# A change to a kernel

A Trainium2 kernel in raw Bass. Each change is traced through the code before it is run; then its result is given, and at the end why.

## The inputs

From the reference program:

~~~python
kernel_name = 'mk_gnn_preln_d1_gnn_r16_8da1f6'
~~~

The reference program's inputs, by name, type and shape:

~~~text
x: float32 [6250, 64]
src: int32 [206250]
dst: int32 [206250]
edge_attr_64: float32 [206250, 64]
L0_gnn_enc_node_w: float32 [64, 64]
L0_gnn_enc_node_b: float32 [64]
L0_gnn_enc_edge_w: float32 [64, 64]
L0_gnn_enc_edge_b: float32 [64]
L0_gnn_ln_g: float32 [4, 64]
L0_gnn_ln_b: float32 [4, 64]
L0_gnn_mlp1_w: float32 [4, 64, 128]
L0_gnn_mlp1_b: float32 [4, 128]
L0_gnn_mlp_ln_g: float32 [4, 128]
L0_gnn_mlp_ln_b: float32 [4, 128]
L0_gnn_mlp2_w: float32 [4, 128, 64]
L0_gnn_mlp2_b: float32 [4, 64]
L0_gnn_t: float32 [4]
~~~

## The kernel

This version passes the check below. Parts that the changes do not touch are left out, as marked.

~~~python
from contextlib import ExitStack
import numpy as np
import concourse.bass as bass
from concourse import mybir
from concourse.alu_op_type import AluOpType as ALU
FP32 = mybir.dt.float32
BF16 = mybir.dt.bfloat16
I32 = mybir.dt.int32
ACT = mybir.ActivationFunctionType
AX = mybir.AxisListType
EPS_MSG = 1e-07
# ... lines 12 to 21 stand in the diff
        self.mid = edges // 2
        self.b_tile = (self.mid - 64) // 128
# ... lines 24 to 31 left out
        assert self.ns_lo >= 128 * (self.pairs - 1) and self.ns_hi + self.NP < nodes + 128
        self.RP = 2 * self.NP + 128
# ... lines 34 to 45 stand in the diff
        self.SP = max(self.S)
        self.voff = [sum(self.V[:d]) for d in range(self.ND + 1)]
        self.units = [(0,)] + [(d, d + 1) for d in range(1, self.ND, 2)]
        self.where = {d: (u, i) for u, ds in enumerate(self.units) for i, d in enumerate(ds)}
        self.RT = self.NN + 1
        self.TC = -(--(-edges // 128) // 127)
        self.CH = 128 * self.TC
# ... lines 53 to 58 stand in the diff
               ("b", 128), ("g1", 1), ("bb1", 1), ("t", 1), ("flip", 1), ("move", 1)):
    PACK[_n] = (_at, _at + _w)
    _at += _w
PACK_COLS = _at
# ... lines 63 to 69 stand in the diff
    _at += _w
CONST_COLS = _at
KEEP_COLS = CONST["wn"][0]
class Count:
    def __init__(self, sem):
        self.sem, self.n = sem, 0
    def __call__(self, ins, by=1):
        ins.then_inc(self.sem, by)
        self.n += by
        return self.n
class Landed:
    def __init__(self, sem):
        self.sem, self.n = sem, 0
    def __call__(self, ins):
        ins.then_inc(self.sem, 16)
        self.n += 16
        return self.sem, self.n
def scratch(nc, S, T):
    def dram(name, shape, dt=FP32):
        T[name] = nc.dram_tensor(name, shape, dt, kind="Internal").ap()
    dram("tbl", [2 * S.RP, 64])
    dram("slotd", [128 * S.CH, 1], I32)
    dram("ovd", [128 * S.CH, 1])
    dram("srt", [S.NN, 4])
# ... lines 94 to 100 stand in the diff
    ND, G = S.ND, S.G
    top = ExitStack()
    def sb(name, shape, dt=FP32, ctx=None):
        return (ctx or top).enter_context(nc.sbuf_tensor(name, shape, dt))
    with top:
        sems = [top.enter_context(nc.semaphore(f"m{i}")) for i in range(56)]
        assert [s.num for s in sems] == list(range(sems[0].num, sems[0].num + len(sems)))
        names = iter(sems)
        pe_s, ve_s, ae_s = (next(names) for _ in range(3))
        ld_s = [next(names) for _ in range(8)]
        st_s = [next(names) for _ in range(8)]
        pk_s, io_s, x_s, e_s, o_s = (next(names) for _ in range(5))
        gq_s = [next(names) for _ in range(16)]
        def fresh():
            return Count(pe_s), Count(ve_s), Count(ae_s)
        def clear_all():
            nc.all_engine_barrier()
            GP.dma_reset(range(gq_s[0].num, gq_s[-1].num + 1))
            GP.sem_clear(range(sems[0].num, sems[-1].num + 1))
            nc.all_engine_barrier()
        def vwait(value):
            VE.wait_ge(ve_s, value)
        def awaits(engine, *tokens):
            for token in tokens:
                engine.wait_ge(*token)
        bank = [top.enter_context(nc.psum_tensor(f"bank{i}", [128, 512], FP32)) for i in range(8)]
# ... lines 127 to 129 left out
        ident, iota, be, prow, base, full, iota1, we = (
# ... lines 131 to 133 left out
        zpw = sb("zpw", [128, ND, 96])
        zp = zpw[:, :, :].bitcast(BF16)
        srt = sb("srt_t", [128, ND, 4])
# ... lines 137 to 169 left out
        def straight(steps):
            while True:
                try:
                    next(steps)
                except StopIteration as e:
                    return e.value
# ... lines 176 to 194 left out
        def encode_edges(P, A, ctx, begin):
            ea = sb("ea_in", [128, 4, 1024], FP32, ctx)
            es = sb("es_out", [128, 4, 1024], FP32, ctx)
            ea_l = [Landed(s) for s in st_s[0:4]]
            es_l = [Landed(s) for s in gq_s[0:4]]
            k_enc, k_ev, ea_at, es_at = {}, {}, {}, {}
            def load(b):
                if b >= 4:
                    SP.wait_ge(pe_s, k_enc[b - 4])
                ea_at[b] = ea_l[b % 4](SP.dma_start(
                    ea[:, b % 4, :], T["ea2"][:, 1024 * b:1024 * b + 1024]))
            for b in range(3):
                load(b)
            yield
            for b in range(S.SB):
                if b + 3 < S.SB:
                    load(b + 3)
                awaits(PE, ea_at[b])
                if b >= 2:
                    PE.wait_ge(ae_s, k_ev[b - 2])
                else:
                    awaits(PE, *begin())
                for q in range(8):
                    k = PE.matmul(
                        bank[2 * (b % 2) + q // 4][:, 128 * (q % 4):128 * (q % 4) + 128],
                        ea[:, b % 4, 128 * q:128 * q + 128], we, start=True, stop=True)
                k_enc[b] = P(k)
                AE.wait_ge(pe_s, k_enc[b])
                if b >= 4:
                    awaits(AE, es_at[b - 4])
                for q in (0, 1):
                    k_ev[b] = A(AE.copy(es[:, b % 4, 512 * q:512 * q + 512],
                                        bank[2 * (b % 2) + q][:, :]))
                AE.wait_ge(ae_s, k_ev[b])
                es_at[b] = es_l[b % 4](AE.dma_start(
                    T["enc"][2048 * b:2048 * b + 2048, :].rearrange("(p t) f -> p (t f)", t=16),
                    es[:, b % 4, :]))
                yield
            return [es_at[b] for b in range(S.SB - 4, S.SB)]
        def prepare():
            P, V, A = fresh()
            W = S.CH + 128
            with ExitStack() as pc:
# ... lines 238 to 260 stand in the diff
                sq = sb("sq", [128, 2, 512], FP32, pc)
                n2 = 2 * S.pairs
                mu = sb("mu", [128, 4, n2], FP32, pc)
                mui = sb("mui", [128, n2], I32, pc)
                one = sb("one", [128, 128], FP32, pc)
# ... lines 266 to 270 left out
                ni = sb("ni", [128, 3, ND], I32, pc)
# ... lines 272 to 274 left out
                tmp = sb("tmp", [128, ND], FP32, pc)
                ext = sb("ext", [128, 1], FP32, pc)
                d_l, m_l, s_l, c_l, x_l, t_l, r_l = (Landed(s) for s in ld_s[0:7])
                rw_l = [Landed(s) for s in gq_s[4:8]]
                ov_l, srt_l = Landed(gq_s[10]), Landed(gq_s[11])
                z_l, w_l = Landed(st_s[5]), Landed(st_s[6])
# ... lines 281 to 284 left out
                got_s = s_l(SP.dma_start(sc[:, :], bass.AP(T["sl2"].tensor, 0,
                                                           [[S.CH, 128], [1, W]])))
                c_l(AE.dma_start(cst[:, :], T["cst"][:, KEEP_COLS:CONST_COLS]))
                got_c = c_l(AE.dma_start(keep[:, :], T["cst"][:, 0:KEEP_COLS]))
# ... lines 289 to 294 stand in the diff
                for _ in range(24):
                    PE.matmul(bank[7][:, 0:128], one[:, :], one[:, :], start=True, stop=True)
                awaits(PE, got_c, got_x)
                groups = [(g, min(4, S.pairs - g)) for g in range(0, S.pairs, 4)]
                k_q, k_v, k_p, k_m = {}, {}, {}, {}
                def variances(i):
                    g, n = groups[i]
                    PE.wait_ge(ae_s, k_q[i])
# ... lines 303 to 315 left out
                for i, (g, n) in enumerate(groups):
                    c0, w = 128 * g, 128 * n
                    if i >= 2:
                        PE.wait_ge(ae_s, k_q[i - 2])
# ... lines 320 to 323 left out
                    AE.wait_ge(pe_s, k)
                    if i >= 2:
                        AE.wait_ge(pe_s, k_v[i - 2])
# ... lines 327 to 333 stand in the diff
                awaits(VE, got_m, got_c)
                k_junk = {}
# ... lines 336 to 344 left out
                GP.wait_ge(ve_s, k)
                row_at, k_row = {}, {}
                def fetch_rows(d):
                    if d >= 4:
                        GP.wait_ge(ve_s, k_row[d - 4])
# ... lines 350 to 352 left out
                def count_rows():
# ... lines 354 to 357 left out
                    for d in range(ND):
                        awaits(VE, row_at[d])
# ... lines 360 to 370 left out
                awaits(VE, got_s, got_d)
# ... lines 372 to 384 left out
                N = S.CH + 64
# ... lines 386 to 407 left out
                k_rp = V(VE.scalar_tensor_tensor(rp, cf, 512.0, rl, ALU.mult, ALU.add))
                PE.wait_ge(ve_s, k_rp)
# ... lines 410 to 415 stand in the diff
                k = V(VE.tensor_reduce(ext[:, :], same[:, :], AX.X, ALU.min))
                vwait(k)
                V(VE.tensor_scalar(bad[:, 0:1], ext[:, :], 0.0, None, ALU.is_lt))
# ... lines 419 to 424 left out
                vwait(k)
                k_eight = V(VE.tensor_copy(eight, sh[:, 0:N]))
# ... lines 427 to 433 stand in the diff
                                                ALU.mult, ALU.add))
                    vwait(k)
                    k = V(VE.scalar_tensor_tensor(eq[:, 1, :], run[:, 0:N], 1.0, eq[:, 0, :],
                                                  ALU.is_equal, ALU.mult))
                    vwait(k)
# ... lines 439 to 445 stand in the diff
                vwait(k)
                k = V(VE.tensor_tensor(cell[:, 64:W], cell[:, 64:W], eight, ALU.add))
                k = V(VE.tensor_tensor_scan(run[:, 0:N], same[:, :], dup[:, :], 0.0,
# ... lines 449 to 455 stand in the diff
                k = V(VE.tensor_tensor(same[:, :], same[:, :], dup[:, :], ALU.mult))
                vwait(k)
# ... lines 458 to 461 left out
                k = V(VE.scalar_tensor_tensor(sh[:, 0:S.CH], sc[:, 128:W], 128.0,
                                              same[:, 64:N], ALU.mult, ALU.add))
# ... lines 464 to 482 stand in the diff
                k = straight(rsqrt_steps(V, mu[:, 0, :], mu[:, 1, :], mu[:, 2, :], mu[:, 3, :],
                                         mui[:, :], k))
                vwait(k)
                for i, (g, n) in enumerate(groups):
                    encode(i)
                    VE.wait_ge(pe_s, k_p[i])
# ... lines 489 to 493 left out
                vwait(k_m[len(groups) - 1])
                k_zo = V(VE.tensor_tensor(zo[:, :, :], zs[:, :, :], nb[:, None, :].broadcast_to(
                    [128, S.pairs, 128]), ALU.add))
                k_zz = V(VE.tensor_tensor(zs[:, :, :], zs[:, :, :], c["bn"][:, None, :]
                                          .broadcast_to([128, S.pairs, 128]), ALU.add))
# ... lines 499 to 505 left out
                for lo in (0, S.RT):
                    z_at = z_l(SP.dma_start(T["ztab"][lo:lo + 1, :], zrow[:, :]))
                vwait(k_zo)
                for j0, s in ((0, 0), (1, 1)):
                    n, at = S.pairs - j0, S.pairs * s
# ... lines 511 to 520 left out
                for lo in (1, S.RT + 1):
                    z_at = z_l(SP.dma_start(T["ztab"][lo:lo + S.NN, 64:160].rearrange(
                        "(b p) c -> p b c", p=128), zpw[:, :, :]))
                vwait(k_deg)
                V(VE.tensor_copy(oneb[:, :], one[:, :]))
                V(VE.tensor_copy(lowb[:, :], c["lower"]))
                NB = 64 * ND
                flat = key[:, :, :].rearrange("p a b -> p (a b)")[:, 0:NB]
# ... lines 529 to 538 stand in the diff
                vwait(k)
                k = V(VE.tensor_tensor(ov, ov, tmp[:, :], ALU.mult))
# ... lines 541 to 545 left out
                for i, a in enumerate(range(0, NB, 512)):
                    w = min(512, NB - a)
                    if i >= 2:
                        PE.wait_ge(ae_s, k_b[i - 2])
# ... lines 550 to 554 left out
                    AE.wait_ge(pe_s, k)
                    k_b[i] = A(AE.copy(before[:, a:a + w], bank[4 + i % 2][:, 0:w]))
                    VE.wait_ge(pe_s, k)
# ... lines 558 to 564 left out
                VE.wait_ge(ae_s, k_b[len(k_b) - 1])
# ... lines 566 to 575 left out
                GP.wait_ge(ve_s, k)
# ... lines 577 to 580 left out
                awaits(SP, srt_at)
                got_r = r_l(SP.dma_start(srt[:, :, :], T["srt"].rearrange("(d p) c -> p d c",
                                                                          p=128)))
                awaits(VE, got_r, got_t)
# ... lines 585 to 599 left out
                VE.wait_ge(pe_s, k)
                k = V(VE.tensor_reduce(tot[:, 0:1], bank[4][:, 0:5], AX.X, ALU.add))
                vwait(k)
# ... lines 603 to 609 stand in the diff
            with ExitStack() as fc:
                z = sb("z", [128, S.pairs, 128], FP32, fc)
                npd = sb("npd", [128, ND], FP32, fc)
                wri = sb("wri", [128, ND], I32, fc)
                dci = sb("dci", [128, ND], I32, fc)
                outi = sb("outi", [128, ND], I32, fc)
                ovi = sb("ovi", [128, S.voff[-1]], I32, fc)
# ... lines 617 to 619 left out
                VE.memset(h[:, :, :], 0.0).then_inc(e_s, 1)
                VE.wait_ge(e_s, 1)
                VE.sem_clear(e_s)
# ... lines 623 to 633 left out
                with nc.Fori(0, S.L - 1) as i:
                    layer(i, "mid", layer_args)
# ... lines 636 to 642 stand in the diff
            assert max(KP) <= 128 and max(MP) <= 128
            rpi = sb("rpi", [128, ND], I32, yc)
            cmb = sb("cmb", [128, 2, 2, 64], I32, yc)
# ... lines 646 to 649 left out
            edge = sb("edge", [128, 2, 64 * max(KP + MP)], FP32, yc)
# ... lines 651 to 654 left out
            code = sb("code", [128, 2, 128], FP32, yc)
            lct = sb("lct", [128, S.first], BF16, yc)
            lcf = sb("lcf", [128, G - S.first], FP32, yc)
            cbf = sb("cbf", [128, 2, 512], FP32, yc)
            idb = sb("idb", [128, 128], BF16, yc)
            cb = sb("cb", [128, 4, 512], BF16, yc)
# ... lines 661 to 666 stand in the diff
            V(VE.tensor_tensor(npd[:, :], full, srt[:, :, 1], ALU.subtract))
# ... lines 668 to 677 stand in the diff
            def fetch(u):
                for i, d in enumerate(units[u]):
                    if u >= 2:
                        GP.wait_ge(ve_s, k["kc"][u - 2])
# ... lines 682 to 684 left out
                if u >= 2:
                    awaits(GP, at["cell"][u - 2])
# ... lines 687 to 694 left out
            def fill(work, to, *waits):
                m = n_fill[0]
                n_fill[0] += 1
                if m >= 4:
                    PE.wait_ge(ae_s, k["ev"][m - 4])
                q, src = work(bank[4 + m % 4])
                q = P(q)
                AE.wait_ge(pe_s, q)
# ... lines 703 to 706 left out
            def turn_codes(u):
                kk, n = K[u], M[u]
                awaits(VE, at["cmb"][u])
                for i, d in enumerate(units[u]):
# ... lines 711 to 717 left out
                    if u:
                        VE.wait_ge(pe_s, k["turned"])
# ... lines 720 to 733 left out
            def turn_edges(u):
                awaits(PE, at["edge"][u])
# ... lines 736 to 746 left out
            def spread(u):
                kp, mp = KP[u], MP[u]
                VE.wait_ge(ae_s, k["kct"][u])
                for a in range(0, 128, 7):
# ... lines 751 to 753 left out
                    if g >= 3:
                        VE.wait_ge(pe_s, k["put"][g - 3])
# ... lines 756 to 760 left out
                    if a == 0:
                        PE.wait_ge(ae_s, k["byk"])
# ... lines 763 to 772 left out
            def turn_back(u):
                mp = MP[u]
                PE.wait_ge(ae_s, k["bys"])
# ... lines 776 to 791 left out
                SP.wait_ge(ae_s, q)
                for i, d in enumerate(units[u]):
                    a = 64 * M[u] * i
# ... lines 795 to 848 stand in the diff
                elif wide == 2:
                    to = to.rearrange("p (a t i) -> p a t i", t=2, i=128)
                    for t in (0, 1):
                        q = V(VE.tensor_scalar(
                            to[:, :, t, :], wave.rearrange("p (a i) -> p a i", i=128),
                            prow[:, t:t + 1], None, ALU.is_equal))
                else:
                    for j in range(len(four)):
                        q = V(VE.tensor_tensor(
                            to[:, 1024 * j:1024 * j + 1024].rearrange("p (t i) -> p t i", i=128),
# ... lines 859 to 864 stand in the diff
                    for steps in list(two):
                        try:
                            next(steps)
# ... lines 868 to 885 stand in the diff
                        both.append(turn_edges(u + 1))
# ... lines 887 to 898 stand in the diff
            (z, h, npd, wri, dci, outi, ovi, xb, gb, mx, top_x, cm, ds, nt, zb, zr) = args
            final = tag == "last"
            P, V, A = fresh()
            lc = ExitStack()
            with lc:
# ... lines 904 to 906 left out
                oh = sb("oh_" + tag, [128, 2, 128 * S.ones[-1]], BF16, lc)
                xg = zr if final else None
                gps = bank[0:4]
                both, NA, NB = bank[4:6], bank[6], bank[7]
# ... lines 911 to 919 left out
                at = {n: {} for n in ("x", "oh", "g", "xg")}
# ... lines 921 to 938 left out
                def load_oh(d):
                    if d >= 2:
                        SP.wait_ge(pe_s, k["pass"][d - 2])
# ... lines 942 to 944 left out
                def gathers(d):
                    if d >= 2:
                        GP.wait_ge(ve_s, k["over"][d - 2])
# ... lines 948 to 952 left out
                def passes(d, j):
                    if j == 0:
                        awaits(PE, at["oh"][d])
# ... lines 956 to 971 left out
                def add(d, j):
                    if j == 0:
                        awaits(VE, at["x"][d])
                    VE.wait_ge(pe_s, k["pass"][d, j])
                    lo, hi = 8 * j, min(G, 8 * j + 8)
                    x = x_of(d, lo, hi)
                    k["add"][d] = V(VE.tensor_tensor(x, gps[j % n_gp][:, 0:64 * (hi - lo)], x,
                                                     ALU.add))
# ... lines 980 to 982 left out
                def over(d):
                    awaits(VE, at["g"][d], at["x"][d])
                    x = x_of(d, G, S.S[d])
                    k["over"][d] = V(VE.tensor_tensor(x, gb[d % 2][:, 0:64 * S.V[d]], x, ALU.add))
                def most(d):
                    n, src = S.S[d], xb[d % 2]
                    q = max(k["over"][d], k["add"][d])
                    if d >= 2:
                        VE.wait_ge(ae_s, k["cm"][d - 2])
# ... lines 992 to 1007 left out
                def sub(d, i):
# ... lines 1009 to 1011 left out
                    if n >= n_ep:
                        VE.wait_ge(pe_s, k["sums"][ring_user[n - n_ep]])
# ... lines 1014 to 1023 left out
                def mul(d, i):
                    a, b = slices(d)[i]
                    r = ring(d, i)
                    VE.wait_ge(ae_s, k["exp"][d, i])
# ... lines 1028 to 1041 left out
                def fold(d):
                    u, i = S.where[d]
                    VE.wait_ge(pe_s, k["sums"][d, len(slices(d)) - 1])
# ... lines 1045 to 1051 left out
                def node_unit(u):
# ... lines 1053 to 1151 left out
                    parts = zb[:, r, :, 64:160].bitcast(BF16)
# ... lines 1153 to 1167 left out
                now = {"unit": None, "part": None}
                def steps(n, last):
                    for _ in range(n):
                        if now["unit"] and now["part"] != last:
                            part = next(now["unit"], "end")
# ... lines 1173 to 1192 left out
                row0 = (S.L - 1) % 2 * S.RT + 1 if final else (number % 2) * S.RT + 1
# ... lines 1194 to 1251 left out
        def general_layers(gs):
            NP, NT = S.NP, S.NT
# ... lines 1254 to 1263 left out
            we, wn, bn, cen, ms = (gcst[:, slice(*CONST[n])] for n in ("we", "wn", "bn", "cen",
# ... lines 1265 to 1274 left out
            P, V, A = fresh()
            with ExitStack() as pc:
# ... lines 1277 to 1283 left out
                zo = sb("gzo", [128, 4, 128], FP32, pc)
# ... lines 1285 to 1367 left out
            def node_pair(j, cnt, row0, n_io):
                P, V, A = cnt
# ... lines 1370 to 1448 left out
            def general():
                with ExitStack() as gc:
# ... lines 1451 to 1469 left out
                    def one_tile(sweep, s, t):
                        P, V, A = fresh()
# ... lines 1472 to 1506 left out
                        def col(tile, i):
# ... lines 1508 to 1532 left out
            last = S.pairs - 1
            out_parts = [(0, 1)] + ([(1, last)] if last > 1 else []) + [(last, last + 1)]
            ov = h[:, :, :].rearrange("p j (s f) -> p j s f", s=2)
# ... lines 1536 to 1551 left out
            with nc.Fori(0, S.L) as number:
                SP.dma_start(pack[:, :], T["pack"][bass.ds(number, 1), :, :].rearrange(
                    "a p c -> (a p) c")).then_inc(pk_s, 16)
                row0 = ((number + 1) % 2) * S.RP
                nodes = {}
                P, V, A = fresh()
# ... lines 1558 to 1578 left out
def lay_out(S, a):
    N, E, NP, NT = S.N, S.E, S.NP, S.NT
# ... lines 1581 to 1621 left out
    part = np.arange(128, dtype=f32)[:, None]
# ... lines 1623 to 1652 left out
def kernel(**inputs):
# ... lines 1654 to 1656 left out
    S = Shapes(a["x"].shape[0], a["src"].shape[0], a["L0_gnn_t"].shape[0])
    laid = lay_out(S, a)
    nc = bacc.Bacc("TRN2", target_bir_lowering=False, num_devices=1)
    T = {k: nc.dram_tensor("in_" + k, list(v.shape), mybir.dt.from_np(v.dtype),
                           kind="ExternalInput").ap() for k, v in laid.items()}
    T["out"] = nc.dram_tensor("out_0", [S.front + S.NN, 64], FP32, kind="ExternalOutput").ap()
# ... lines 1663 to 1666 left out
~~~

## The check

Each version is built for the chip and then run in the instruction-level simulator with its race detector on. The run must end, and the outputs must be finite and agree with the reference within bounds. A version can fail by a data race, a semaphore race, a deadlock, NaN or inf, wrong values, a read of memory that it has not written, or a refusal by the build. The simulator fills memory that was never written with NaN and refuses most reads of bytes that still belong to an earlier tile.

## Change 1, to the kernel above

~~~diff
--- before.py
+++ after.py
@@ -12,10 +12,11 @@
 LN_EPS = 1e-05
 NEG = -3.0e38
 RSQRT_SEED = 0x5F3759DF
-OVER = (35, 20, 18, 17, 17, 16, 15, 15, 14, 14, 13, 13, 13, 12, 12, 12, 12, 11, 11, 11, 11, 10,
-        10, 10, 10, 10, 9, 9, 9, 9, 8, 8, 8, 8, 8, 7, 7, 7, 7, 6, 6, 6, 6, 5, 5, 5, 4, 4, 3)
+OVER = (39, 22, 20, 19, 18, 18, 17, 16, 16, 16, 15, 15, 15, 14, 14, 14, 13, 13, 13, 13, 12, 12, 12,
+        12, 11, 11, 11, 11, 11, 10, 10, 10, 10, 9, 9, 9, 9, 8, 8, 8, 8, 7, 7, 7, 6, 6, 5, 5, 4)
 OH_PARTS = 8
-EDGES = (64,) + (56,) * 6 + (48,) * 18 + (45,) * 5 + (42,) * 19
+EDGES = (64,) + (54,) * 2 + (50,) * 2 + (48,) * 4 + (46,) * 8 + (44,) * 8 + (42,) * 8 + (40,) * 16
+SCATTERED = 16
 class Shapes:
     def __init__(self, nodes, edges, layers):
         self.N, self.E, self.L = nodes, edges, layers
@@ -34,12 +35,12 @@
         self.ND = -(-nodes // 128)
         self.NN = 128 * self.ND
         assert self.ND == len(OVER) == len(EDGES) == 2 * self.pairs - 1
-        self.first = 1 + self.ND // 2
+        self.first, self.eight = 1 + self.ND // 2, 3
         self.groups = [(0, 1)] + [(b, 2) for b in range(1, self.ND, 2)]
-        self.groups += [(b, 8) for b in range(1, self.ND, 8)]
+        self.groups += [(b, 8) for b in range(8 * self.eight - 7, self.ND, 8)]
         self.G = len(self.groups)
         self.ones = [sum(n for _, n in self.groups[:s]) for s in range(self.G + 1)]
-        assert self.ND % 8 == 1 and self.G == 31
+        assert self.ND % 8 == 1 and self.G == 29
         self.V = OVER
         self.K = EDGES
         self.S = [self.G + v for v in self.V]
@@ -53,6 +54,8 @@
         self.NC = -(-edges // 512)
         self.SB = -(-(edges + 64) // 2048)
         self.at = [128 * sum(self.S[:d]) for d in range(self.ND + 1)]
+        self.put = list(range(self.ND - SCATTERED, self.ND))
+        assert SCATTERED % 2 == 0 and len({self.K[d] for d in self.put}) == 1
 PACK = {}
 _at = 0
 for _n, _w in (("w1", 256), ("w2", 64), ("b1", 256), ("b2", 128), ("g", 128),
@@ -63,7 +66,7 @@
 CONST = {}
 _at = 0
 for _n, _w in (("ident", 128), ("iota", 128), ("be", 128), ("prow", 8),
-               ("base", 31), ("full", 49), ("iota1", 128), ("we", 128), ("wn", 128), ("bn", 128), ("cen", 128),
+               ("base", 29), ("full", 49), ("iota1", 128), ("we", 128), ("wn", 128), ("bn", 128), ("cen", 128),
                ("ms", 2), ("lower", 128), ("shift", 128), ("wrap", 128), ("node", 49),
                ("bins", 64), ("most_v", 49), ("most_k", 49), ("real", 49)):
     CONST[_n] = (_at, _at + _w)
@@ -94,7 +97,7 @@
     dram("zraw", [S.NN, 64])
     dram("ztab", [2 * S.RT, 160])
     dram("enc", [2048 * S.SB, 64])
-    dram("ecell", [S.at[-1], 64])
+    dram("ecell", [S.at[-1] + 128, 64])
     dram("ohd", [S.ND, OH_PARTS, 128, 128 * S.ones[-1] // OH_PARTS], BF16)
 def build(nc, S, T):
     PE, VE, AE, GP, SP = nc.tensor, nc.vector, nc.scalar, nc.gpsimd, nc.sync
@@ -238,23 +241,24 @@
                 cst = sb("cst", [128, CONST_COLS - KEEP_COLS], FP32, pc)
                 c = {n: cst[:, a - KEEP_COLS:b - KEEP_COLS] for n, (a, b) in CONST.items()
                      if a >= KEEP_COLS}
-                dc = sb("dc", [128, W], I32, pc)
-                sc = sb("sc", [128, W], I32, pc)
+                ints = sb("ints", [128, 2, W], I32, pc)
+                floats = sb("floats", [128, 2, W], FP32, pc)
+                dc, sc = ints[:, 0, :], ints[:, 1, :]
+                cell, run = floats[:, 0, :], floats[:, 1, :]
                 sh = sb("sh", [128, W], I32, pc)
-                cell = sb("cell", [128, W], FP32, pc)
                 key = sb("key", [128, 2, W], BF16, pc)
                 eq = sb("eq", [128, 2, S.CH + 64], BF16, pc)
                 dup = sb("dup", [128, S.CH + 64], BF16, pc)
                 same = sb("same", [128, S.CH + 64], FP32, pc)
-                run = sb("run", [128, W], FP32, pc)
                 smp = sb("smp", [128, S.NC], I32, pc)
                 rw = sb("rw", [128, 4, 576], I32, pc)
                 junk = sb("junk", [128, 3, 576], BF16, pc)
+                clr = sb("clr", [128, 64 * S.S[S.put[0]]], FP32, pc)
                 tin = sb("tin", [128, S.L], FP32, pc)
                 xt = sb("xt", [128, S.NP], FP32, pc)
                 zs = sb("zs", [128, S.pairs, 128], FP32, pc)
                 zo = sb("zo", [128, S.pairs, 128], FP32, pc)
-                sh2 = run[:, :].bitcast(I32)
+                sh2 = run.bitcast(I32)
                 eight, win = key[:, 0, 0:S.CH + 64], key[:, 1, 0:S.CH + 64]
                 xr = zo[:, :, :].rearrange("p j c -> p (j c)")
                 rest = sb("rest", [128, S.pairs, 64], FP32, pc)
@@ -289,6 +293,7 @@
                 got_x = x_l(AE.dma_start(xt[:, :], T["xt2"]))
                 got_t = t_l(AE.dma_start(tin[:, :], bass.AP(T["t"].tensor, 0,
                                                             [[0, 128], [1, S.L]])))
+                GP.memset(clr[:, :], 0.0).then_inc(e_s, 1)
                 k_one = V(VE.memset(one[:, :], 1.0))
                 V(VE.memset(zrow[:, :], 0.0))
                 PE.wait_ge(ve_s, k_one)
@@ -327,7 +332,9 @@
                     A(AE.activation(sq[:, i % 2, 0:w], bank[i % 2][:, 0:w], ACT.Square))
                     k_q[i] = A(AE.activation(xr[:, c0:c0 + w], bank[i % 2][:, 0:w], ACT.Relu))
                 variances(len(groups) - 1)
-                encoded = straight(encode_edges(P, A, pc, lambda: [(ae_s, k_q[len(groups) - 1])]))
+                encoding = encode_edges(P, A, pc, lambda: [(ae_s, k_q[len(groups) - 1])])
+                for _ in range(1 + 3 * S.SB // 4):
+                    next(encoding)
                 nodes = c["node"]
                 cf, rl, rp, rend, deg, ov, rank = (nod[:, i, 0:ND] for i in range(7))
                 V(VE.memset(nod[:, 2, ND:ND + 1], float(S.E)))
@@ -410,6 +417,13 @@
                 PE.matmul(bank[4][:, 0:ND], c["shift"], nod[:, 2, 0:ND], start=True, stop=False)
                 k_sh = P(PE.matmul(bank[4][:, 0:ND], c["wrap"], nod[:, 2, 1:ND + 1],
                                    start=False, stop=True))
+                VE.wait_ge(pe_s, k_sh)
+                k_re = V(VE.tensor_copy(rend, bank[4][:, 0:ND]))
+                k_e = V(VE.tensor_scalar(tmp[:, :], bank[4][:, 0:ND], -1.0, 0.0, ALU.add, ALU.max))
+                vwait(k_e)
+                k_oi = V(VE.tensor_copy(ni[:, 1, :], tmp[:, :]))
+                k_deg = V(VE.tensor_tensor(deg, rend, rp, ALU.subtract))
+                encoded = straight(encoding)
                 k_same = V(VE.tensor_tensor(same[:, :], dc[:, 64:W], dc[:, 63:W - 1],
                                             ALU.subtract))
                 vwait(k_same)
@@ -427,7 +441,7 @@
                 k_win = V(VE.memset(win, 0.0))
                 for j in range(S.G - S.first):
                     vwait(max(k_eight, k_win))
-                    k = V(VE.scalar_tensor_tensor(eq[:, 0, :], eight, j + 1.0, dup[:, :],
+                    k = V(VE.scalar_tensor_tensor(eq[:, 0, :], eight, float(S.eight + j), dup[:, :],
                                                   ALU.is_equal, ALU.mult))
                     vwait(max(k, k_same))
                     k = V(VE.tensor_tensor_scan(run[:, 0:N], same[:, :], eq[:, 0, :], 0.0,
@@ -439,7 +453,7 @@
                     k_win = V(VE.tensor_tensor(win, win, eq[:, 1, :], ALU.add))
                 vwait(k_win)
                 V(VE.tensor_tensor(dup[:, :], dup[:, :], win, ALU.subtract))
-                k = V(VE.scalar_tensor_tensor(eight, eight, S.first - 1.0, cell[:, 64:W],
+                k = V(VE.scalar_tensor_tensor(eight, eight, float(S.first - S.eight), cell[:, 64:W],
                                               ALU.add, ALU.subtract))
                 vwait(k)
                 k = V(VE.tensor_tensor(eight, eight, win, ALU.mult))
@@ -449,7 +463,14 @@
                                             ALU.mult, ALU.add))
                 vwait(k)
                 SP.wait_ge(ve_s, k)
-                w_l(SP.dma_start(T["ovd"].rearrange("(p c) o -> p (c o)", p=128), run[:, 64:N]))
+                v_at = Landed(st_s[7])(SP.dma_start(T["ovd"].rearrange("(p c) o -> p (c o)", p=128),
+                                                    run[:, 64:N]))
+                GP.wait_ge(ve_s, k_oi)
+                awaits(GP, v_at)
+                for d in range(ND):
+                    ov_at = ov_l(GP.indirect_dma_start(
+                        ov[:, d:d + 1], None, T["ovd"],
+                        bass.IndirectOffsetOnAxis(ap=ni[:, 1, d:d + 1], axis=0)))
                 k = V(VE.scalar_tensor_tensor(same[:, :], run[:, 0:N], float(G - 1), cell[:, 64:W],
                                               ALU.add, ALU.subtract))
                 vwait(k)
@@ -464,19 +485,10 @@
                 SP.wait_ge(ve_s, k)
                 w_at = w_l(SP.dma_start(T["slotd"].rearrange("(p c) o -> p (c o)", p=128),
                                         sh[:, 0:S.CH]))
-                VE.wait_ge(pe_s, k_sh)
-                k_re = V(VE.tensor_copy(rend, bank[4][:, 0:ND]))
-                k_e = V(VE.tensor_scalar(tmp[:, :], bank[4][:, 0:ND], -1.0, 0.0, ALU.add, ALU.max))
-                vwait(k_e)
-                k_oi = V(VE.tensor_copy(ni[:, 1, :], tmp[:, :]))
-                vwait(k_oi)
-                k_deg = V(VE.tensor_tensor(deg, rend, rp, ALU.subtract))
-                GP.wait_ge(ve_s, k_oi)
-                awaits(GP, w_at)
-                for d in range(ND):
-                    ov_at = ov_l(GP.indirect_dma_start(
-                        ov[:, d:d + 1], None, T["ovd"],
-                        bass.IndirectOffsetOnAxis(ap=ni[:, 1, d:d + 1], axis=0)))
+                SP.wait_ge(e_s, 1)
+                for d in S.put:
+                    c_at = r_l(SP.dma_start(T["ecell"][S.at[d]:S.at[d + 1], :].rearrange(
+                        "(p s) f -> p (s f)", p=128), clr[:, 0:64 * S.S[d]]))
                 V(VE.tensor_tensor(nb[:, :], c["bn"], be, ALU.add))
                 VE.wait_ge(pe_s, k_v[len(groups) - 1])
                 k = V(VE.tensor_scalar(mu[:, 0, :], bank[7][:, 0:n2], LN_EPS, None, ALU.add))
@@ -529,10 +541,9 @@
                 ohr = flat.rearrange("p (b d) -> p b d", b=64)
                 zero = eq[:, :, :].rearrange("p a b -> p (a b)")[:, 0:NB]
                 before = xt[:, 0:NB]
-                total, scan = (t[:, :, :].rearrange("p j c -> p (j c)")[:, 0:NB] for t in (zo, zs))
+                total, scan = (t.rearrange("p a w -> p (a w)")[:, 0:NB] for t in (
+                    ints[:, :, :].bitcast(FP32), floats[:, :, :]))
                 k_zero = V(VE.memset(zero, 0.0))
-                for e in (VE, AE):
-                    awaits(e, z_at)
                 vwait(k_zero)
                 k = V(VE.tensor_scalar(tmp[:, :], deg, 0.0, None, ALU.is_gt))
                 awaits(VE, ov_at)
@@ -603,7 +614,7 @@
                 k = V(VE.tensor_scalar(tot[:, 1:2], tot[:, 0:1], 0.0, None, ALU.is_equal))
                 vwait(k)
                 k_fast = V(VE.tensor_copy(flag[:, :], tot[:, 1:2]))
-                awaits(SP, z_at, *encoded)
+                awaits(SP, z_at, w_at, c_at, *encoded)
                 for e in (PE, VE, AE, GP, SP):
                     e.wait_ge(ve_s, k_fast)
         def sorted_path():
@@ -636,7 +647,8 @@
                 layer(S.L - 1, "last", layer_args)
         def lay(z, npd, wri, dci, outi, ovi, yc):
             P, V, A = fresh()
-            units, last = S.units, len(S.units) - 1
+            units = S.units[:-SCATTERED // 2]
+            last = len(units) - 1
             K = [S.K[ds[0]] for ds in units]
             M = [S.S[ds[0]] for ds in units]
             KP, MP = ([len(ds) * v[u] for u, ds in enumerate(units)] for v in (K, M))
@@ -661,6 +673,21 @@
             oh = sb("oh_lay", [128, 128 * S.ones[-1]], BF16, yc)
             cm_l, ed_l = ([Landed(s) for s in gq_s[a:a + 2]] for a in (4, 8))
             zg_l, oh_l = Landed(gq_s[6]), Landed(st_s[3])
+            KS, half = S.K[S.put[0]], S.K[S.put[0]] // 2
+            rph = sb("rph", [128, ND], I32, yc)
+            row0 = sb("row0", [128, 2], FP32, yc)
+            pcm = sb("pcm", [128, 2, KS], I32, yc)
+            psl = sb("psl", [128, 2, KS], I32, yc)
+            pval = sb("pval", [128, KS], FP32, yc)
+            psk = sb("psk", [128, 2, KS], FP32, yc)
+            psr = sb("psr", [128, 2, KS], FP32, yc)
+            pto = sb("pto", [128, KS], FP32, yc)
+            ptg = sb("ptg", [128, 2, KS], I32, yc)
+            prows = zpw[:, :, :].rearrange("p b c -> p (b c)")[
+                :, 21 * max(MP):21 * max(MP) + 128 * half].rearrange("p (h w) -> p h w", h=2)
+            pcode = sb("pcode", [128, 64], FP32, yc)
+            hit = sb("hit", [128, 20 * KS], FP32, yc)
+            pcm_l, pe_l, sc_l = ([Landed(s) for s in gq_s[a:a + 2]] for a in (10, 12, 14))
             ec_l = [Landed(s) for s in st_s[4:6]]
             k_rpi = V(VE.tensor_copy(rpi[:, :], srt[:, :, 0]))
             k_dci = V(VE.tensor_copy(dci[:, :], srt[:, :, 2]))
@@ -668,10 +695,13 @@
             V(VE.tensor_scalar(wri[:, :], srt[:, :, 2], float(S.RT + 1), None, ALU.add))
             V(VE.tensor_scalar(outi[:, :], srt[:, :, 2], float(S.front), None, ALU.add))
             k_idb = V(VE.tensor_copy(idb[:, :], ident))
+            k_rph = V(VE.tensor_scalar(rph[:, :], srt[:, :, 0], float(half), None, ALU.add))
+            k_row0 = V(VE.tensor_scalar(row0[:, 1:2], prow[:, 0:1], float(S.at[-1]), None,
+                                        ALU.add))
             k_z = V(VE.memset(z[:, 0, 64:128], 0.0))
             k = {n: {} for n in ("kc", "kct", "ev", "hot", "spread", "put", "code", "bc", "cast",
-                                 "eq", "split")}
-            at = {n: {} for n in ("cmb", "edge", "cell", "oh")}
+                                 "eq", "split", "ptg", "pick")}
+            at = {n: {} for n in ("cmb", "edge", "cell", "oh", "pcm", "prows", "sc")}
             n_fill, n_hot, n_four = [0], [0], [0]
             fours = [[0]] + [list(range(a, min(a + 4, S.first))) for a in range(1, S.first, 4)]
             fours += [list(range(a, min(a + 4, G))) for a in range(S.first, G, 4)]
@@ -795,54 +825,56 @@
                     at["cell"][u] = ec_l[u % 2](SP.dma_start(
                         T["ecell"][S.at[d]:S.at[d + 1], :].rearrange("(p s) f -> p (s f)", p=128),
                         edge[:, u % 2, a:a + 64 * S.S[d]]))
-            def matrices(u):
+            def unit_matrices(u):
+                VE.wait_ge(ae_s, k["code"][u])
                 for i, d in enumerate(units[u]):
-                    own = code[:, u % 2, M[u] * i:M[u] * i + S.S[d]]
-                    VE.wait_ge(ae_s, k["code"][u])
-                    if n_four[0]:
-                        VE.wait_ge(pe_s, k["bc"][n_four[0] - 1])
-                    V(VE.tensor_tensor(lcf[:, :], own[:, S.first:G], base[:, S.first:G],
-                                       ALU.subtract))
-                    k_lc = V(VE.tensor_tensor(lct[:, :], own[:, 0:S.first], base[:, 0:S.first],
-                                              ALU.subtract))
-                    k["split"][u] = V(VE.tensor_copy(ovi[:, S.voff[d]:S.voff[d + 1]],
-                                                     own[:, G:S.S[d]]))
-                    then = None
-                    for four in fours + [None]:
-                        if four:
-                            m = n_four[0]
-                            n_four[0] += 1
-                            PE.wait_ge(ve_s, max(k_lc, k_idb))
-                            if m >= 4:
-                                PE.wait_ge(ae_s, k["cast"][m - 4])
-                            wide = S.groups[four[0]][1]
-                            for j, s in enumerate(four):
-                                if wide < 8:
-                                    col, by = lct[:, s:s + 1], idb[:, :]
-                                else:
-                                    col, by = lcf[:, s - S.first:s - S.first + 1], ident
-                                q = PE.matmul(bank[m % 4][:, 128 * j:128 * j + 128],
-                                              col.broadcast_to([128, 128]), by, start=True,
-                                              stop=True)
-                            k["bc"][m] = P(q)
-                            AE.wait_ge(pe_s, k["bc"][m])
-                            if m >= 4:
-                                AE.wait_ge(ve_s, k["eq"][m - 4])
-                            w = 128 * len(four)
-                            wave = cb[:, m % 4, 0:w] if wide < 8 else cbf[:, m % 2, 0:w]
-                            k["cast"][m] = A(AE.copy(wave, bank[m % 4][:, 0:w]))
-                        if then:
-                            compare(d, *then)
-                        then = (m, four, wide, wave) if four else None
-                        yield
-                    SP.wait_ge(ve_s, k["eq"][n_four[0] - 1])
-                    at["oh"][d] = oh_l(SP.dma_start(
-                        T["ohd"][d].rearrange("c p w -> p c w"),
-                        oh[:, :].rearrange("p (c w) -> p c w", c=OH_PARTS)))
+                    yield from matrices(d, code[:, u % 2, M[u] * i:M[u] * i + S.S[d]])
+                k["split"][u] = k["split", units[u][-1]]
+            def matrices(d, own):
+                if n_four[0]:
+                    VE.wait_ge(pe_s, k["bc"][n_four[0] - 1])
+                V(VE.tensor_tensor(lcf[:, :], own[:, S.first:G], base[:, S.first:G],
+                                   ALU.subtract))
+                k_lc = V(VE.tensor_tensor(lct[:, :], own[:, 0:S.first], base[:, 0:S.first],
+                                          ALU.subtract))
+                k["split", d] = V(VE.tensor_copy(ovi[:, S.voff[d]:S.voff[d + 1]],
+                                                 own[:, G:S.S[d]]))
+                then = None
+                for four in fours + [None]:
+                    if four:
+                        m = n_four[0]
+                        n_four[0] += 1
+                        PE.wait_ge(ve_s, max(k_lc, k_idb))
+                        if m >= 4:
+                            PE.wait_ge(ae_s, k["cast"][m - 4])
+                        wide = S.groups[four[0]][1]
+                        for j, s in enumerate(four):
+                            if wide < 8:
+                                col, by = lct[:, s:s + 1], idb[:, :]
+                            else:
+                                col, by = lcf[:, s - S.first:s - S.first + 1], ident
+                            q = PE.matmul(bank[m % 4][:, 128 * j:128 * j + 128],
+                                          col.broadcast_to([128, 128]), by, start=True,
+                                          stop=True)
+                        k["bc"][m] = P(q)
+                        AE.wait_ge(pe_s, k["bc"][m])
+                        if m >= 4:
+                            AE.wait_ge(ve_s, k["eq"][m - 4])
+                        w = 128 * len(four)
+                        wave = cb[:, m % 4, 0:w] if wide < 8 else cbf[:, m % 2, 0:w]
+                        k["cast"][m] = A(AE.copy(wave, bank[m % 4][:, 0:w]))
+                    if then:
+                        compare(d, *then)
+                    then = (m, four, wide, wave) if four else None
+                    yield
+                SP.wait_ge(ve_s, k["eq"][n_four[0] - 1])
+                at["oh"][d] = at["oh"]["last"] = oh_l(SP.dma_start(
+                    T["ohd"][d].rearrange("c p w -> p c w"),
+                    oh[:, :].rearrange("p (c w) -> p c w", c=OH_PARTS)))
             def compare(d, m, four, wide, wave):
                 VE.wait_ge(ae_s, k["cast"][m])
-                if four[0] == 0 and d:
-                    awaits(VE, at["oh"][d - 1])
+                if four[0] == 0 and "last" in at["oh"]:
+                    awaits(VE, at["oh"]["last"])
                 to = oh[:, 128 * S.ones[four[0]]:128 * S.ones[four[-1] + 1]]
                 if wide == 1:
                     q = V(VE.tensor_scalar(to, wave, prow[:, 0:1], None, ALU.is_equal))
@@ -859,6 +891,93 @@
                             wave[:, 128 * j:128 * j + 128][:, None, :].broadcast_to([128, 8, 128]),
                             prow[:, :, None].broadcast_to([128, 8, 128]), ALU.is_equal))
                 k["eq"][m] = q
+            def fetch_half(j, h):
+                if j:
+                    awaits(GP, at["sc"][j - 1, h])
+                d, start = S.put[j], (rpi, rph)[h]
+                at["prows"][j, h] = pe_l[h](GP.indirect_dma_start(
+                    prows[:, h, :], None, T["enc"],
+                    bass.IndirectOffsetOnAxis(ap=start[:, d:d + 1], axis=0)))
+            def fetch_slots(j):
+                d = S.put[j]
+                u, i = S.where[d]
+                if j >= 2:
+                    GP.wait_ge(ve_s, k["ptg"][j - 2])
+                at["pcm"][j] = pcm_l[j % 2](GP.indirect_dma_start(
+                    pcm[:, j % 2, :], None, T["slotd"],
+                    bass.IndirectOffsetOnAxis(ap=rpi[:, d:d + 1], axis=0)))
+                at["z"] = zg_l(GP.indirect_dma_start(
+                    z[:, u, 64 * i:64 * i + 64], None, T["zraw"],
+                    bass.IndirectOffsetOnAxis(ap=dci[:, d:d + 1], axis=0)))
+            def targets(j):
+                d, r = S.put[j], j % 2
+                if j >= 2:
+                    vwait(k["pick"][j - 2])
+                    awaits(VE, at["sc"][j - 2, 1])
+                q0 = V(VE.tensor_scalar(row0[:, 0:1], prow[:, 0:1], S.S[d] - 1.0,
+                                        float(S.at[d] - S.at[-1]), ALU.mult, ALU.add))
+                q1 = V(VE.tensor_scalar(pval[:, :], iota[:, 0:KS], srt[:, d, 1:2], None,
+                                        ALU.is_lt))
+                awaits(VE, at["pcm"][j])
+                q2 = V(VE.tensor_scalar(psl[:, 0, :], pcm[:, r, :], 127, None, ALU.bitwise_and))
+                q3 = V(VE.tensor_scalar(psl[:, 1, :], pcm[:, r, :], 7, None,
+                                        ALU.logical_shift_right))
+                vwait(max(q0, q1, q2))
+                q = V(VE.scalar_tensor_tensor(pto[:, :], psl[:, 0, :], row0[:, 0:1], pval[:, :],
+                                              ALU.add, ALU.mult))
+                V(VE.scalar_tensor_tensor(psk[:, r, :], psl[:, 0, :], 1.0, pval[:, :], ALU.add,
+                                          ALU.mult))
+                vwait(max(q3, q, k_row0))
+                V(VE.tensor_scalar(psr[:, r, :], psl[:, 1, :], 1.0, None, ALU.add))
+                k["ptg"][j] = V(VE.tensor_scalar(ptg[:, r, :], pto[:, :], row0[:, 1:2], None,
+                                                 ALU.add))
+                vwait(k["ptg"][j])
+            def scattering():
+                fetch_slots(0)
+                fetch_half(0, 0)
+                fetch_half(0, 1)
+                targets(0)
+                for j in range(SCATTERED):
+                    if j + 1 < SCATTERED:
+                        fetch_slots(j + 1)
+                    for e in range(KS):
+                        h = e // half
+                        if e % half == 0:
+                            awaits(GP, at["prows"][j, h])
+                            GP.wait_ge(ve_s, k["ptg"][j])
+                        a = 64 * (e % half)
+                        at["sc"][j, h] = sc_l[h](GP.indirect_dma_start(
+                            T["ecell"], bass.IndirectOffsetOnAxis(ap=ptg[:, j % 2, e:e + 1],
+                                                                  axis=0),
+                            prows[:, h, a:a + 64], None))
+                        if e == 5 and j:
+                            fetch_half(j, 1)
+                        if e == half + 5 and j + 1 < SCATTERED:
+                            fetch_half(j + 1, 0)
+                            targets(j + 1)
+                        yield
+            def put_matrices(j):
+                d, r = S.put[j], j % 2
+                vwait(k["ptg"][j])
+                if j:
+                    vwait(k["split", S.put[j - 1]])
+                for a in range(0, S.S[d], 20):
+                    n = min(20, S.S[d] - a)
+                    now = hit[:, 0:n * KS].rearrange("p (s k) -> p s k", k=KS)
+                    if a:
+                        vwait(q)
+                    q = V(VE.tensor_tensor(
+                        now, iota1[:, a:a + n][:, :, None].broadcast_to([128, n, KS]),
+                        psk[:, r, :][:, None, :].broadcast_to([128, n, KS]), ALU.is_equal))
+                    vwait(q)
+                    q = V(VE.tensor_tensor(now, now, psr[:, r, :][:, None, :].broadcast_to(
+                        [128, n, KS]), ALU.mult))
+                    vwait(q)
+                    q = V(VE.tensor_reduce(pcode[:, a:a + n], now, AX.X, ALU.add))
+                    yield
+                vwait(q)
+                k["pick"][j] = q
+                yield from matrices(d, pcode[:, 0:S.S[d]])
             def one_by_one(*two):
                 two = list(two)
                 while two:
@@ -868,18 +987,27 @@
                             yield
                         except StopIteration:
                             two.remove(steps)
-            GP.wait_ge(ve_s, max(k_z, k_rpi, k_dci))
+            def chained(*parts):
+                for part in parts:
+                    yield from part
+            scatters = scattering()
+            each = -(-SCATTERED * KS // (2 * len(units)))
+            def scatter(n):
+                for _ in range(n):
+                    next(scatters, None)
+            GP.wait_ge(ve_s, max(k_z, k_rpi, k_dci, k_rph))
             fetch(0)
             fetch(1)
             turn_codes(0)
             for _ in turn_edges(0):
                 pass
-            making, owed = iter(()), 0.0
+            making = iter(())
             for u in range(len(units) + 1):
                 if u <= last:
                     for i, _ in enumerate(spread(u)):
-                        if i % 2:
+                        for _ in range(1 + i % 2):
                             next(making, None)
+                    scatter(each)
                     both = [turn_back(u)]
                     if u < last:
                         turn_codes(u + 1)
@@ -887,12 +1015,19 @@
                     for i, _ in enumerate(one_by_one(*both)):
                         if i % 2:
                             next(making, None)
+                    scatter(each)
                     if u + 2 <= last:
                         fetch(u + 2)
                 for _ in making:
                     pass
-                making = matrices(u) if u <= last else iter(())
-            awaits(SP, *(at["cell"][u] for u in (last - 1, last)), at["oh"][ND - 1], at["z"])
+                making = chained(*([put_matrices(u)] if u < SCATTERED else []),
+                                 *([unit_matrices(u)] if u <= last else []))
+            for _ in scatters:
+                pass
+            for _ in making:
+                pass
+            awaits(SP, *(at["cell"][u] for u in (last - 1, last)), at["oh"]["last"], at["z"],
+                   *(at["sc"][SCATTERED - 1, h] for h in (0, 1)))
             vwait(V.n)
             clear_all()
         def layer(number, tag, args):
~~~

### Trace

1. Hunks in order.
 - OVER, EDGES, SCATTERED: V and K tables.
 - Shapes: `eight` = 3, four 8-wide groups, G = 29.
 - `S.put` = last 16 blocks; `base` 29 columns.
 - ecell gains 128 rows.
 - prepare: `ints`, `floats` replace dc, sc, cell, run; `clr` added, memset on GP with e_s.
 - encode split in two; rend/tmp/ni/deg moved up.
 - `eight` constants.
 - ovd store moved to st_s[7], ov gathers moved up.
 - 16 zero stores to ecell on `r_l` (ld_s[6]).
 - total/scan moved off zo/zs, z_at waits dropped.
 - final SP waits gain w_at, c_at.
 - lay: scatter path on gq_s[10:16], new tiles, generators rearranged.

2. Tables. OVER counts 23 + 26 = 49. EDGES counts 1+2+2+4+8+8+8+16 = 49. `groups`: 1 + 24 + (17, 25, 33, 41) = 29, matching the assert. ones[-1] = 1+48+32 = 81, and 128*81/8 = 1296 is whole. `S.put` is 33..48, all K = 40, so half = 20. `S.units[:-SCATTERED // 2]` is `[:-8]`, leaving 17 of 25 units, blocks 0..32. max(KP) = 108 and max(MP) = 2*51 = 102, within 128. These agree.

3. Are the 8-wide slots still numbered right? j = 0..3 compares `eight` with 3..6, and block 17 is (17-1)/8+1 = 3. The slot is 3 + (25-3) = 25 = S.first. Edges with values 1 or 2 and `dup` set fall to overflow, which has larger V. The host lines that fill `base` are left out.

4. Split encode. The generator uses banks 0..3; the shift matmul and `k_re` use bank 4. The second part follows k_sh on PE. Its loads wait on pe_s values emitted earlier, and nothing VE needs before k_rp comes from that part. `k_deg` reads rend, written by k_re before k_e, covered by `vwait(k_e)`. No cycle appears.

5. Do total and scan overwrite live bytes? They cover ints (dc, sc) and floats (cell, run). The only DMA reading these late is the ovd store from `run[:, 64:N]`. GP has `awaits(GP, v_at)` before the ov gathers, and VE has `awaits(VE, ov_at)` in that block. The store is therefore done before VE passes that wait. The lines writing total and scan are left out. The slotd store reads sh, which is not reused here. Its w_at is now awaited by SP at the end.

6. Zero stores. `GP.memset(clr...).then_inc(e_s, 1)` and `SP.wait_ge(e_s, 1)` order the fill; clr is 64*38 columns and S[33] = 38 is the largest of put. Sixteen stores increment `r_l` by 16 each, so `c_at` = (ld_s[6], 256). Later, `got_r = r_l(SP.dma_start(srt...))` uses the same counter: got_r = (ld_s[6], 272).

7. Who waits on ld_s[6]? VE waits for 272 with `awaits(VE, got_r, got_t)`, the full total of 17 DMAs, so that is sound. SP then has `awaits(SP, z_at, w_at, c_at, *encoded)`, a wait for 256, with got_r already issued on SP. Is there an order between the sixteen stores finishing and got_r incrementing? Before got_r, SP waits srt_at, which comes from GP scatters; no printed GP line waits on c_at. No printed SP line waits on ld_s[6] before got_r.

8. On ld_s[6] taken alone, 256 can be made of partial counts from several. The Trainium skill's DMA page says completion is not FIFO per issuing engine, and that two DMAs in flight sharing one semaphore let a wait for a partial count pass before the earlier one has landed. Unless an earlier wait on SP proves the sixteen stores complete, this wait can be met by different increments. The author separated v_at from w_l for ovd, yet here one counter carries both kinds of transfer. Lines 585 to 599 are left out; they could in principle make SP wait on something after VE's 272, but nothing printed does.

9. Does the data suffer? After c_at, SP waits `ve_s` for k_fast, which VE issues after its 272 wait. So the zeroing has landed before the engines pass k_fast. The suspicion is about the semaphore wait, not ecell's contents.

10. Scatter targets. q0 gives p*(S-1) + at[d] - at[-1]; adding slot and then row0 column 1 (p + at[-1]) gives at[d] + p*S + slot. An invalid entry gives at[-1] + p. Inside one scatter the rows differ by p. Across scatters of one j, for example e = 38 and e = 39 of a node of degree 30, both write at[-1]+p with no wait between. Up to 20 scatters per half are in flight. That is two unordered DRAM writes to a row nobody reads. By the Trainium skill, two DMAs on one queue are not ordered, so it is a second suspicion, a data race.

11. Is slot reuse in the scatter safe? `fetch_half(j, 1)` at e = 5 awaits at["sc"][j-1, 1]; scatters with h = 1 begin at e = 20 behind prows. `targets(j+1)` waits at["sc"][j-1, 1] after later h = 1 increments, but GP only issued them after that value was reached, so that wait is unambiguous. ptg of j-1 half 0: fetch_half(j, 0) waited for it before fetch_slots(j+1) on GP, and VE awaits that pcm. It closes.

12. Python keys: targets(j) is emitted at scatter number 40j-14 and needs pick[j-2]. For j = 2 that is 66, reached in the second call of u = 1 (57, then 76), after spread(1) consumed put_matrices(0), whose pick comes at its third step. For j = 15 it is 586, reached at u = 15 (589), with pick[13] set in u = 14. put_matrices(15) runs in u = 16 with ptg[15] already present. The total is 17*38 = 646 against 640 steps. No missing key.

13. prows ends at 21*102 + 2560 = 4702 of zpw's 49*96 = 4704 words; it fits. The spread lines that use the first part are left out. pcode reuse is covered by `vwait(k["split", S.put[j - 1]])`, and oh by at["oh"]["last"].

14. Weighing: c_at's wait for 256 while got_r's 16 is outstanding on the same semaphore occurs in prepare, before lay and its scatters. It exists on every schedule, since SP issues got_r before that wait. The dump-row writes come later. The forecast is a semaphore race on ld_s[6], with the dump rows as the next candidate; a checker that treats one queue as ordered would let both through.

Verdict before the run: it fails with a semaphore race (chance of passing: 41 in 100).

### Result

The version failed with a data race.

~~~text
RaceCondition: Single-core race (core 0)
WRITE(ecell) without proper synchronization with prior op WRITE(ecell) that updates m39 to 80, but this WRITE only waited on m39 >= 0. Both are SDMA packets (numbered per (queue, engine) ring, over the whole run, in the order their producers registered them): prior is packet #186 on SWDGE queue 0 (qPoolDynamic) engine 5; current is packet #187 on SWDGE queue 0 (qPoolDynamic) engine 5: same ring (engine 5), but no packet from #186 up to (not including) #187 carries DMB or WB, and a bit on the later packet itself orders nothing before it. Remedy: DMB or WB on the earlier packet (or one between t [cut]
Prior Instruction I-4093 :  PL DMACopy out=[dt.float32@ecell_set:[[64, 258560], [1, 64]]] in=[dt.float32@zpw_set+3678:[[4704, 128], [1, 64]], dt.int32@ptg_set+24:[[80, 128], [1, 1]], R[Pool_last_index_4091]] queue=qPoolDynamic mode=Copy oob_is_err=True cce_op=AluOpType.bypass single_packet=False ant_dge_precooked=False  update:S[m39]+=16
Current Instruction I-4096 :  PL DMACopy out=[dt.float32@ecell_set:[[64, 258560], [1, 64]]] in=[dt.float32@zpw_set+3742:[[4704, 128], [1, 64]], dt.int32@ptg_set+25:[[80, 128], [1, 1]], R[Pool_last_index_4094]] queue=qPoolDynamic mode=Copy oob_is_err=True cce_op=AluOpType.bypass single_packet=False ant_dge_precooked=False  update:S[m39]+=16
~~~

## Trying a fix

Step 10 found it: both writes are on `ecell`; m39 is `gq_s[15]`, `sc_l[1]`, 80 marks the fifth scatter, and `ptg_set+24` and `+25` are e = 24 and 25 of j = 0. Each e needs spare rows. Step 7's `c_at` wait is replaced too. The message is cut.

~~~diff
--- before.py
+++ after.py
@@ -98,5 +98,5 @@
     dram("ztab", [2 * S.RT, 160])
     dram("enc", [2048 * S.SB, 64])
-    dram("ecell", [S.at[-1] + 128, 64])
+    dram("ecell", [S.at[-1] + 128 * S.K[S.put[0]], 64])
     dram("ohd", [S.ND, OH_PARTS, 128, 128 * S.ones[-1] // OH_PARTS], BF16)
 def build(nc, S, T):
@@ -615,5 +615,5 @@
                 vwait(k)
                 k_fast = V(VE.tensor_copy(flag[:, :], tot[:, 1:2]))
-                awaits(SP, z_at, w_at, c_at, *encoded)
+                awaits(SP, z_at, w_at, got_r, *encoded)
                 for e in (PE, VE, AE, GP, SP):
                     e.wait_ge(ve_s, k_fast)
@@ -926,7 +926,13 @@
                 q = V(VE.scalar_tensor_tensor(pto[:, :], psl[:, 0, :], row0[:, 0:1], pval[:, :],
                                               ALU.add, ALU.mult))
-                V(VE.scalar_tensor_tensor(psk[:, r, :], psl[:, 0, :], 1.0, pval[:, :], ALU.add,
-                                          ALU.mult))
+                q = V(VE.scalar_tensor_tensor(psk[:, r, :], psl[:, 0, :], 1.0, pval[:, :], ALU.add,
+                                              ALU.mult))
                 vwait(max(q3, q, k_row0))
+                q = V(VE.scalar_tensor_tensor(pval[:, :], pval[:, :], -1.0, iota[:, 0:KS],
+                                              ALU.add, ALU.mult))
+                vwait(q)
+                q = V(VE.scalar_tensor_tensor(pto[:, :], pval[:, :], -128.0, pto[:, :],
+                                              ALU.mult, ALU.add))
+                vwait(q)
                 V(VE.tensor_scalar(psr[:, r, :], psl[:, 1, :], 1.0, None, ALU.add))
                 k["ptg"][j] = V(VE.tensor_scalar(ptg[:, r, :], pto[:, :], row0[:, 1:2], None,
~~~

An invalid entry now goes to at[-1] + 128e + p, inside the 5120 spare rows; a valid one adds zero. Between j and j + 1 the same e is ordered by `fetch_half`'s wait on GP. Waiting for `got_r` counts all 17 DMAs on ld_s[6]. No SBUF tile is added, and the row numbers are exact in fp32. What remains is a later fault that this race hid, in the new scatter or matrix code, or wrong values. Chance of passing: 73 in 100.

The patched version passed the check.

The run confirms that separate spare rows end the reported race; the patched version was not run on a chip. The patch cures the fault without a wait between scatters, and costs 4992 more rows of `ecell` and two vector operations per `targets` call. The `got_r` hunk was not tested alone. It gives up no overlap at that point, since SP waits for `k_fast` next, and that comes after VE's wait for 272. `c_at` is left unused.

## Why change 1 failed

The message states the deciding rule: without DMB or WB, the ring alone does not order a write after an earlier write on the same ring, so the later one needs a wait for the earlier DMA's semaphore, and this one only waited on m39 >= 0. The Trainium skill's DMA page agrees: when a later descriptor completes, an earlier one on that engine's queue has finished its read, but perhaps not its write. That nobody reads the row does not matter to the checker.

Before the change `ecell` was filled by direct stores from `edge`, each to its own block's rows S.at[d] to S.at[d + 1], so no two of them shared a row.

A chip would likely not be harmed by the failing version. The former `ecell` ended at `S.at[-1]`, and the unchanged layer code read within it, so either writer may win (not run, and most of the layer code is left out).

The trace in hindsight. Step 10 found the fault, on another pair than the reported one: e = 38 and e = 39 "both write at[-1]+p with no wait between". Step 14 then ranked it second. It took for granted that the checker would reject `awaits(SP, z_at, w_at, c_at, *encoded)`, and it allowed that a checker "that treats one queue as ordered would let both through". The message shows that a shared SWDGE ring is not taken as order between two writes.

The run stopped on a write in `lay`, and the predicted report on ld_s[6] did not come; the message does not say why. Step 9 had already shown that VE's wait for 272, followed by `k_fast`, orders the zeroing. That left only the wait for 256, whereas step 10 had two plain writes to one address with nothing between them.

The DMA page does support the worry about a shared semaphore, and the patched version no longer waits for 256: SP waits for `got_r`, the full 272. The other recounted figures, 646 steps against 640 and 4702 of 4704 words, hold.

To carry over. When a change masks entries of successive indirect writes to a spare row, check that two writes in flight never share that row; a common queue does not order them, and a row that nobody reads still counts as a race for this checker.
